# A change to a kernel

A Trainium2 kernel in raw Bass. Each change is traced through the code before it is run; then its result is given, and at the end why.

## The inputs

The reference program's inputs, by name, type and shape:

~~~text
x: float32 [16, 128, 128]
cond_1024: float32 [16, 128]
L0_cond_Wx: float32 [128, 512]
L0_cond_Wh: float32 [128, 512]
L0_cond_b: float32 [512]
L0_attn_Wq: float32 [128, 16, 64]
L0_attn_Wkv_down: float32 [128, 32]
L0_attn_Wk_up: float32 [32, 16, 64]
L0_attn_Wv_up: float32 [32, 16, 64]
L0_attn_Wout: float32 [16, 64, 128]
L0_cond2_Wz: float32 [256, 128]
L0_cond2_bz: float32 [128]
L0_cond2_Wr: float32 [256, 128]
L0_cond2_br: float32 [128]
L0_cond2_Wh: float32 [256, 128]
L0_cond2_bh: float32 [128]
L0_cond2_Wp: float32 [128, 128]
L0_cond2_bp: float32 [128]
L0_ffn_gate_w: float32 [8, 128]
L0_ffn_w1: float32 [8, 128, 512]
L0_ffn_b1: float32 [8, 512]
L0_ffn_w2: float32 [8, 512, 128]
L0_ffn_b2: float32 [8, 128]
~~~

## The kernel

This version passes the check below. Parts that the changes do not touch are left out, as marked.

~~~python
import numpy as np
import concourse.bass as bass
from concourse import mybir
from contextlib import ExitStack
B, T, D = 16, 128, 128
H, HD, LD = 16, 64, 32
E, F = 8, 512
# ... lines 8 to 92 stand in the diff
    bf16 = mybir.dt.bfloat16
    ALU = mybir.AluOpType
    ACT = mybir.ActivationFunctionType
    AX = mybir.AxisListType
    ctx = ExitStack()
    with ctx:
        def sb(name, shape, dt=f32):
            return ctx.enter_context(nc.sbuf_tensor(name, shape, dt))
# ... lines 101 to 104 left out
        ident = sb("ident", [128, 128])
        ident16 = sb("ident16", [128, 128], bf16)
# ... lines 107 to 110 left out
        cmask = sb("cmask", [128, 4, TB], bf16)
        bias = sb("bias", [128, 2, 128])
        biasP = sb("biasP", [128, 2, 128], bf16)
        b1 = sb("b1", [128, E, FC])
# ... lines 115 to 117 left out
        still = sb("still", [128, 512], bf16)
# ... lines 119 to 127 left out
        Wvo = sb("Wvo", [128, HG, D])
# ... lines 129 to 138 left out
        w1hi = sb("w1hi", [128, E, F], f16)
        w1lo = sb("w1lo", [128, E, F], f16)
        w2 = sb("w2", [128, E, FC, D])
        xT = sb("xT", [128, T * B])
        x1T = sb("x1T", [128, T * B])
# ... lines 144 to 162 left out
        latlo = sb("latlo", [128, B, T], f16)
        latNhi = sb("latNhi", [128, B, LD + 1], f16)
# ... lines 165 to 177 stand in the diff
        Wout = early[:, 2048:4096].rearrange("p (h d) -> p h d", h=H)
        WkT = early[:, 4096:4608].rearrange("p (h c) -> p h c", h=H)
        WvT = early[:, 4608:5120].rearrange("p (h c) -> p h c", h=H)
# ... lines 181 to 186 left out
        gt = sb("gt", [128, 2, E, E])
        rank = sb("rank", [128, 2, E])
        den = sb("den", [128, 2, E])
# ... lines 190 to 196 stand in the diff
        pS = pb("pS", [128, 512])
        pV = pb("pV", [128, 512])
        pC = pb("pC", [128, 512])
        pH = [pb(f"pH{n}", [128, 512]) for n in range(2)]
        pY = pb("pY", [128, 512])
# ... lines 202 to 255 left out
        lat_done = sem("lat_done")
        lat_split = sem("lat_split")
        latn_done = sem("latn_done")
        q_mm = sem("q_mm")
        q_hi = sem("q_hi")
        q_lo = sem("q_lo")
        qbd_done = sem("qbd_done")
        s_mm = sem("s_mm")
        mx_done = sem("mx_done")
        exp_done = sem("exp_done")
        pt_mm = sem("pt_mm")
        pt_done = sem("pt_done")
        pt_split = sem("pt_split")
        o_mm = sem("o_mm")
        rs_done = sem("rs_done")
        on_done = sem("on_done")
        ot_done = sem("ot_done")
        proj_mm = sem("proj_mm")
        x1_done = sem("x1_done")
# ... lines 275 to 281 left out
        route = [sem(f"route{n}") for n in range(2)]
        up_mm = sem("up_mm")
        gelu = sem("gelu")
        down_mm = sem("down_mm")
        acc_done = sem("acc_done")
        stored = [sem(f"stored{n}") for n in range(6)]
        block = ctx.enter_context(nc.Block())
        def whole(t):
            return t[tuple(slice(None) for _ in t.shape)]
        GATE = (slice(0, 3), slice(3, 4))
# ... lines 292 to 302 stand in the diff
            return TB * (p + 1)
        @block.sync
        def _(sp):
# ... lines 306 to 323 left out
            for i in range(NG):
                m, tg = visit_of(i)
                sp.wait_ge(acc_done, ORDER[(m, E - 1, tg)] + 1)
                row = (2 + i) * TOK
# ... lines 328 to 334 stand in the diff
        def _(pool):
            pool.memset(whole(bias), 0.0).then_inc(cleared, 1)
# ... lines 337 to 355 left out
            def split_latents(G):
                c = slice(GS * G, GS * G + GS)
                pool.wait_ge(lat_done, G + 1)
                pool.tensor_copy(lathi[:, :, c], latT[:, :, c]).then_inc(lat_split, 1)
                pool.wait_ge(lat_split, 2 * G + 1)
                pool.tensor_tensor(latlo[:, :, c], latT[:, :, c], lathi[:, :, c], ALU.subtract).then_inc(lat_split, 1)
                pool.wait_ge(lat_split, 2 * G + 2)
# ... lines 363 to 369 stand in the diff
                    pool.wait_ge(s_mm, n - 1)
# ... lines 371 to 377 stand in the diff
                pool.wait_ge(r_cmp, 2 * n + 1)
                pool.tensor_tensor(e, e, tri[:, :, :], ALU.mult).then_inc(r_rank, 1)
# ... lines 380 to 394 left out
        def _(pe):
            def mm(o, lhsT, rhs, start=False, stop=True):
                return nc.tensor.matmul(o, lhsT=lhsT, rhs=rhs, start=start, stop=stop, skip_group_check=True)
            def flat(t):
# ... lines 399 to 415 stand in the diff
                mm(pL[:, :, :, :].rearrange("p g s b -> p (g s b)"), biasP[:, 0, :], ind[:, :], start=True)
                if G == 0:
                    pe.wait_ge(set_lwx, 2)
                    pe.wait_ge(loaded_x0, 16)
                if G == 1:
                    pe.wait_ge(loaded_x, 16)
                for g in range(4):
                    mm(pL[:, g, :, :].rearrange("p s b -> p (s b)"), lWx[:, g, :], xT[:, G * TOK:(G + 1) * TOK])
# ... lines 424 to 435 left out
            def lat_q(G, k):
                hi, lo = (flat(t[:, GS * G + 1:GS * G + GS + 1, :]) for t in (hhi, hlo))
                pe.wait_ge(l_lo, GS * G + GS)
                if G == 0:
                    pe.wait_ge(set_kvd, 2)
# ... lines 441 to 492 stand in the diff
                if routed:
                    pe.wait_ge(r_copy, 2 * routed)
            def values(n, k):
                p, u = divmod(n, NU)
                pe.wait_ge(pt_split, n + 1)
# ... lines 498 to 521 stand in the diff
                    pe.wait_ge(set_gru, 8)
# ... lines 523 to 529 stand in the diff
            def g_step(t):
                s = t % GS
                if t % 4 == 0:
                    pe.wait_ge(g_p, t // 4 + 1)
                    for g in range(2):
                        last = mm(pG[:, g, s, :], gW1[:, g, :], gp)
# ... lines 536 to 544 left out
            def g_candidate(t):
                pe.wait_ge(g_rh, t + 1)
                W = gW1 if t % 4 == 0 else gW2
                mm(pG[:, 2, t % GS, :], W[:, 2, :], gRZ[:, 0, :]).then_inc(g_cand, 1)
            def g_propagate(t):
                pe.wait_ge(g_h, t + 1)
                mm(pG[:, 3, (t + 1) % GS, :], gWp[:, :], g8[:, t, :]).then_inc(g_prop, 1)
# ... lines 552 to 600 stand in the diff
                        last = mm(Y, hid[:, e % NHID, c, TOK * tg:TOK * (tg + 1)], w2[:, e, c, :])
                    last.then_inc(down_mm, 1)
# ... lines 603 to 609 left out
            for k in range(STEPS):
                t, g = k, k - LAG
                prop = 0 <= g < T - 1 and g % 4 == 3
# ... lines 613 to 626 stand in the diff
                if 0 <= g < T:
# ... lines 628 to 657 stand in the diff
                        last = mm(pH[0][:, LD * h:LD * (h + 1)], WqT[:, h, :], WkT[:, h, :], start=(h % 8 == 0))
                    last.then_inc(fold_qk, 1)
                if k in (4, 5):
                    for h in range(8 * (k - 4), 8 * (k - 3)):
                        q, hg = h % HQ, h // HQ
                        last = mm(pH[1][32 * q:32 * q + 32, D * hg:D * (hg + 1)], WvT[:, h, :], Wout[:, h, :], start=True)
                    last.then_inc(fold_vo, 1)
# ... lines 665 to 671 stand in the diff
        def _(act):
            A = nc.scalar.activation
            act.dma_start(whole(h0T), a["h0T"]).then_inc(loaded_h, 16)
            act.dma_start(xT[:, 0:TOK], a["xT"][:, 0:TOK]).then_inc(loaded_x0, 16)
# ... lines 676 to 689 left out
            def setup(k):
# ... lines 691 to 721 left out
                if k in (14, 15):
                    c = slice(512 * (k - 14), 512 * (k - 13))
                    act.wait_ge(set_b2lo, k - 11)
                    A(b2P[96:128, c], b2[96:128, c], ACT.Copy).then_inc(set_b2, 1)
                if k in W1_STEP:
# ... lines 727 to 741 stand in the diff
                act.wait_ge(mx_done, n + 1)
                if n == 0:
                    act.wait_ge(cleared, NCLEAR)
# ... lines 745 to 778 stand in the diff
                if t < T:
# ... lines 780 to 790 stand in the diff
                if t < T:
# ... lines 792 to 805 stand in the diff
        def _(dve):
            V = nc.vector
            V.memset(whole(still), 0.0).then_inc(set_still, 1)
# ... lines 809 to 831 left out
            def setup(k):
# ... lines 833 to 856 left out
                if k == 6:
                    V.tensor_copy(cmask[:, :, :], mask32[:, :].unsqueeze(1).to_broadcast([128, 4, TB])).then_inc(set_mask, 1)
            def lat_copy(G):
                dve.wait_ge(lat_mm, G + 1)
                if G == 0:
# ... lines 862 to 892 stand in the diff
                V.reciprocal(rs[:, :].unsqueeze(2), V_[:, :, LD:LD + 1]).then_inc(rs_done, 1)
            def normalise(n):
                dve.wait_ge(rs_done, n + 1)
# ... lines 896 to 913 stand in the diff
                h = n % 2
                dve.wait_ge(r_mm, n + 1)
                V.tensor_copy(lg[:, h, :], pV[:, 256:256 + E]).then_inc(r_copy, 1)
# ... lines 917 to 919 left out
            def route_first(n):
                h, at = n % 2, 10 * (n // 2)
                dve.wait_ge(r_copy, 2 * n + 1)
                V.tensor_reduce(lmax[:, h, :], lg[:, h, :], AX.X, ALU.max).then_inc(route[h], 1)
                li, lj = lg[:, h, :].unsqueeze(2).to_broadcast([128, E, E]), lg[:, h, :].unsqueeze(1).to_broadcast([128, E, E])
                V.tensor_tensor(eq[:, h, :, :], lj, li, ALU.is_equal).then_inc(r_cmp, 1)
                V.tensor_tensor(gt[:, h, :, :], lj, li, ALU.is_gt).then_inc(r_cmp, 1)
                dve.wait_ge(route[h], at + 1)
                V.tensor_scalar(low[:, h, :], lg[:, h, :], lmax[:, h, 0:1], None, ALU.subtract).then_inc(r_low, 1)
            def route_soft(n):
                h, at = n % 2, 10 * (n // 2)
                dve.wait_ge(r_th, n + 1)
                V.tensor_scalar(den[:, h, :], th[:, h, :], -1.0, 1.0, ALU.mult, ALU.add).then_inc(route[h], 1)
                dve.wait_ge(route[h], at + 2)
                V.reciprocal(den[:, h, :], den[:, h, :]).then_inc(route[h], 1)
                dve.wait_ge(route[h], at + 3)
                V.scalar_tensor_tensor(ex[:, h, :], th[:, h, :], 1.0, den[:, h, :], ALU.add, ALU.mult).then_inc(route[h], 1)
            def route_pick(n):
                h, at = n % 2, 10 * (n // 2)
                dve.wait_ge(route[h], at + 4)
                V.tensor_reduce(sums[:, h, 0:1], ex[:, h, :], AX.X, ALU.add).then_inc(route[h], 1)
                dve.wait_ge(r_rank, 2 * n + 2)
                V.tensor_reduce(rank[:, h, :], gt[:, h, :, :], AX.X, ALU.add).then_inc(r_ranked, 1)
                dve.wait_ge(r_ranked, n + 1)
                V.scalar_tensor_tensor(picked[:, h, :], rank[:, h, :], 2.0, ex[:, h, :], ALU.is_lt, ALU.mult).then_inc(route[h], 1)
                dve.wait_ge(route[h], at + 6)
                V.tensor_reduce(sums[:, h, 1:2], picked[:, h, :], AX.X, ALU.add).then_inc(route[h], 1)
            def route_gates(n):
                m, tg = visit_of(n)
                h, at = n % 2, 10 * (n // 2)
                dve.wait_ge(route[h], at + 7)
                V.scalar_tensor_tensor(sums[:, h, 2:3], sums[:, h, 0:1], 1.0e-9, sums[:, h, 1:2], ALU.mult, ALU.add).then_inc(route[h], 1)
# ... lines 952 to 983 stand in the diff
                if 0 <= g < T:
                    at = T if g % 4 == 0 else g - 1
                    prev, last = g8[:, at, :], T + 1
                    dve.wait_ge(g_tanh, g + 1)
# ... lines 988 to 999 stand in the diff
                    dve.wait_ge(g_b, g + 1)
                    keep = -SH / 2 if g % 4 == 0 else -0.5
                    V.scalar_tensor_tensor(ghi[:, g, :], gA[:, :], keep, gB[:, :], ALU.mult, ALU.add).then_inc(g_hi, 1)
# ... lines 1003 to 1011 left out
                if t < T:
                    dve.wait_ge(l_mul, t + 1)
# ... lines 1014 to 1023 stand in the diff
                    V.tensor_tensor(hfull[:, :], oK[:, :], lC[:, :], ALU.mult).then_inc(l_h, 1)
                    dve.wait_ge(l_h, t + 1)
                    V.tensor_tensor(hlo[:, t + 1, :], hfull[:, :], hhi[:, t + 1, :], ALU.subtract).then_inc(l_lo, 1)
# ... lines 1027 to 1043 stand in the diff
    x = {k: np.asarray(v) for k, v in inputs.items()}
# ... lines 1045 to 1047 left out
    cols = np.arange(4 * TOK) // TOK
# ... lines 1049 to 1086 left out
~~~

## The check

Each version is built for the chip and then run in the instruction-level simulator with its race detector on. The run must end, and the outputs must be finite and agree with the reference within bounds. A version can fail by a data race, a semaphore race, a deadlock, NaN or inf, wrong values, a read of memory that it has not written, or a refusal by the build. The simulator fills memory that was never written with NaN and refuses most reads of bytes that still belong to an earlier tile. The race detector takes semaphore waits and drains, with what follows from them, as order. Queue order serves between TensorE's matmuls and transposes, except in the row-tile case below; on another engine it does not order a compute instruction's write after an earlier compute instruction's read, whatever the distance. It also counts as data races, when nothing orders them, two engines on one PSUM bank and 32-partition quadrant, reads included; two matmuls from different row tiles of one tiling mode into one bank and quadrant; and two Pool instructions in which different Q7 cores both read or both write the same 16 partitions, the cores being counted from each operand's start partition. A wait on an engine's compute instruction covers its earlier compute instructions. Most reads of SBUF or PSUM bytes last written under another tensor's name are refused, padding included.

## Change 1, to the kernel above

~~~diff
--- before.py
+++ after.py
@@ -8,85 +8,96 @@
 GS = 8
 TOK = GS * B
 NG = T // GS
-TB = 16
+TB = 8
 NBLK = T // TB
 HQ = 4
 HG = H // HQ
-NU = B // 2
+NU = B // 4
 FC = F // 128
 NEG = -1.0e30
 SH = 256.0
 SW = 256.0
 SP = SH * SW
 W1_STEP = (17, 18, 19, 20, 21, 22, 23, 25)
-LAG = 30
+LAG = 18
 LAST = T + LAG
-O_S, O_T, O_V = 2, 4, 5
-O_P = (10, 13)
-NVIS = NBLK + 1
-WARM_END = 42
+O_S, O_T, O_V, O_P = 2, 4, 5, 9
+WARM_END = 30
 FOLDS = (2, 3, 4, 5)
 NHID = 8
-UPS = tuple(42 + e for e in range(E))
-DOWNS = ((46, "A", (0, 0)), (47, "A", (1, 0)), (48, "B", (2, 0)), (49, "A", (3, 0)), (50, "A", (4, 0)), (50, "B", (0, 1)),
-         (51, "A", (1, 1)), (51, "B", (2, 1)), (52, "A", (3, 1)), (52, "B", (4, 1)), (53, "B", (5, 0)), (54, "B", (5, 1)),
-         (55, "B", (6, 0)), (57, "B", (6, 1)), (59, "B", (7, 0)), (60, "B", (7, 1)))
+STEPS = LAST + 8
+TILES = [[0]] + [[2 * m - 1, 2 * m] for m in range(1, 7)] + [[13], [14], [15]]
+NVIS = len(TILES)
+UPS_ONE = (0, 0, 1, 1, 2, 2, 3, 3)
+UPS_TWO = (30, 31, 32, 33, 38, 39, 40, 41)
+FIRST_UP = {0: 30, 7: LAST - 8, 8: LAST - 4, 9: LAST}
+DOWNS_TWO = ((34, "A", 0, 0), (34, "B", 0, 1), (35, "A", 1, 0), (35, "B", 1, 1), (36, "A", 2, 0), (36, "B", 2, 1),
+             (37, "B", 3, 0), (38, "B", 3, 1), (42, "A", 4, 0), (42, "B", 4, 1), (43, "A", 5, 0), (43, "B", 5, 1),
+             (44, "A", 6, 0), (44, "B", 6, 1), (45, "B", 7, 0), (46, "B", 7, 1))
+DOWNS_FIRST = ((34, "A"), (34, "B"), (35, "A"), (35, "B"), (36, "A"), (36, "B"), (37, "B"), (38, "B"))
 def unit_at(k, o):
     q, u = divmod(k - o, TB)
     return NU * (q - 1) + u if u < NU and 1 <= q <= NBLK else None
-def half_at(k):
-    for h, o in enumerate(O_P):
-        q, r = divmod(k - o, TB)
-        if r == 0 and 1 <= q <= NBLK:
-            return 2 * (q - 1) + h
-    return None
+def period_at(k):
+    q, r = divmod(k - O_P, TB)
+    return q - 1 if r == 0 and 1 <= q <= NBLK else None
 def latents_at(k):
     return k // GS - 1 if k % GS == 0 and GS <= k <= T else None
 def visit_of(i):
-    return (i + 1) // 2, 0 if i == 0 else (i - 1) % 2
-def tiles_of(m):
-    return [i for i in (2 * m - 1, 2 * m) if 0 <= i < NG]
-def route_step(i):
-    m, tg = visit_of(i)
-    return LAST if i == NG - 1 else TB * m + (30 if i < 2 * m else 44 if 0 < i < NG - 2 else 38)
+    return [(m, tiles.index(i)) for m, tiles in enumerate(TILES) if i in tiles][0]
 def route_stages(i):
-    at = route_step(i)
-    return (at, at + 1, at + 2, at + 2, at + 2) if i >= NG - 2 else (at + 1, at + 2, at + 3, at + 4, at + 5)
-def up_step(m, e):
-    return LAST + e if m == NVIS - 1 else 150 + e if m == NVIS - 2 else TB * m + UPS[e]
+    at = GS * i + (26 if i < NG - 1 else 25)
+    if i > 12:
+        return at, at + 1, at + 2, at + 3, at + 3
+    return at, at + 1, at + 2, at + 6, at + 8
+def up_tasks():
+    tasks = {}
+    for m, tiles in enumerate(TILES):
+        for e in range(E):
+            if len(tiles) == 1:
+                tasks.setdefault((FIRST_UP[m] + UPS_ONE[e], e % 2), []).append((m, e, (0, 1, 2, 3)))
+            else:
+                for half in range(2):
+                    tasks.setdefault((2 * TB * m + UPS_TWO[e], half), []).append((m, e, (2 * half, 2 * half + 1)))
+    return tasks
 def down_groups():
     groups = {}
-    for m in range(NVIS):
-        n = len(tiles_of(m))
-        if m == NVIS - 1:
+    for m, tiles in enumerate(TILES):
+        if len(tiles) == 2:
+            for at, slot, e, tg in DOWNS_TWO:
+                if m == 6 and e == 7:
+                    at, slot = 45, "AB"[tg]
+                groups.setdefault((2 * TB * m + at, slot), []).append((m, e, tg))
+        else:
             for e in range(E):
-                groups.setdefault((LAST + 3 + e, "A"), []).append((m, e, 0))
-        elif m == NVIS - 2:
-            for e in range(E):
-                groups.setdefault((up_step(m, e) + 3, "A"), []).extend((m, e, tg) for tg in range(n))
-        else:
-            for at, slot, (e, tg) in DOWNS:
-                if tg < n:
-                    groups.setdefault((TB * m + at, slot), []).append((m, e, tg))
+                at, slot = DOWNS_FIRST[e] if m == 0 else (FIRST_UP[m] + 4 + e // 2, "AB"[e % 2])
+                groups.setdefault((at, slot), []).append((m, e, 0))
     return groups
-ROUTES = {route_step(i): i for i in range(NG)}
-FIRST, THS, SOFT, PICK, GATES = ({route_stages(i)[n]: i for i in range(NG)} for n in range(5))
-UP_AT = {}
-for _m in range(NVIS):
-    for _e in range(E):
-        UP_AT.setdefault(up_step(_m, _e), []).append((_m, _e))
+ROUTES, FIRST, SOFT, PICK, GATES = ({route_stages(i)[n]: i for i in range(NG)} for n in range(5))
+UPS = up_tasks()
+UP_NO, GELUS = {}, {}
+for _at in sorted(UPS):
+    for _m, _e, _chunks in UPS[_at]:
+        UP_NO[(_m, _e, _at[1])] = len(UP_NO)
+        GELUS[(_m, _e, _at[1])] = (sum(len(c) for at in UPS for m, e, c in UPS[at] if at < _at)) + len(_chunks)
 DOWN_AT = down_groups()
 ORDER = {}
 for _at in sorted(DOWN_AT):
     for _d in DOWN_AT[_at]:
         ORDER[_d] = len(ORDER)
-STEP_OF = {ORDER[_d]: _at for (_at, _slot), _ds in DOWN_AT.items() for _d in _ds}
-STEPS = LAST + 3 + E
-def turned_at(k):
-    n = unit_at(k, O_T)
-    return (n, "C" if n % NU == NU - 1 else "H") if n is not None else None
+def gelus_before(k, half=None):
+    done = [GELUS[(m, e, h)] for (at, h), ups in UPS.items() if at < k and half in (None, h) for m, e, c in ups]
+    return max(done, default=0)
+def gelus_of(m, e):
+    return max(n for (vm, ve, h), n in GELUS.items() if (vm, ve) == (m, e))
+def downs_before(k, slot):
+    return max([ORDER[d] + 1 for (at, sl), ds in DOWN_AT.items() if sl == slot and at < k for d in ds], default=0)
+def count(at, upto):
+    return len([k for k in range(upto) if at(k) is not None])
+TO_GELU = [k for k, half in UPS if half == 0 and (k - 1, 0) not in UPS]
+TO_EXP = [TB + O_S] + [k + 1 for k, half in UPS if half == 0 and (k + 1, 0) not in UPS and k < T]
 def slots_used(m, tg):
-    return len([n for n in range(m) if n % 3 == m % 3 and tg < len(tiles_of(n))])
+    return len([n for n in range(m) if n % 3 == m % 3 and tg < len(TILES[n])])
 def build(nc, a, out):
     f32 = mybir.dt.float32
     f16 = mybir.dt.float16
@@ -165,13 +176,13 @@
         latNlo = sb("latNlo", [128, B, LD + 1], f16)
         qh = sb("qh", [128, 2, 2, B, HG, TB], f16)
         qbd = sb("qbd", [128, 2, 2, 4, HQ, 32], f16)
-        mx = sb("mx", [128, 4])
+        mx = sb("mx", [128, 2, 4])
         P = sb("P", [128, 2, 4, 128])
         PThi = sb("PThi", [128, 2, 4, 128], f16)
         PTlo = sb("PTlo", [128, 2, 4, 128], f16)
         rs = sb("rs", [128, 4])
         On = sb("On", [128, 4, LD])
-        OT = sb("OT", [128, 2, 4, 4, 32])
+        OT = sb("OT", [128, 2, NU, 4, 32])
         hid = sb("hid", [128, NHID, FC, 2 * TOK])
         early = hid[0:HD, :, :, :].rearrange("p s c t -> p (s c t)")
         WqT = early[:, 0:2048].rearrange("p (h d) -> p h d", h=H)
@@ -190,7 +201,7 @@
         ex = sb("ex", [128, 2, E])
         picked = sb("picked", [128, 2, E])
         sums = sb("sums", [128, 2, 4])
-        gates = sb("gates", [128, 2, 2, E])
+        gates = sb("gates", [128, 3, 2, E])
         acc = sb("acc", [128, 3, 2, D])
         pL = pb("pL", [128, 4, GS, B])
         pG = pb("pG", [128, 4, GS, B])
@@ -292,11 +303,11 @@
         HALVES = (0.5, 1.0)
         NCLEAR = 12
         PARTS = (0, 64, 96)
-        def S_of(L):
-            return pS[:, :].rearrange("p (j t) -> p j t", j=4)[:, :, 0:L]
+        def S_of(L, n):
+            return (pS if n % 2 else pH[0])[:, :].rearrange("p (j t) -> p j t", j=4)[:, :, 0:L]
         V_ = pV[:, 0:256].rearrange("p (j c) -> p j c", j=4)
-        def seq(t, p, h):
-            return t[:, :].rearrange("p (t b) -> p t b", b=B)[:, TB * p:TB * (p + 1), 8 * h:8 * h + 8].rearrange("p t b -> p b t")
+        def seq(t, p):
+            return t[:, :].rearrange("p (t b) -> p t b", b=B)[:, TB * p:TB * (p + 1), :].rearrange("p t b -> p b t")
         def bank_of(slot):
             return pV if slot == "A" else pY
         def keys(p):
@@ -328,7 +339,7 @@
                 sp.dma_start(out[row:row + TOK, :], acc[:, m % 3, tg, :]).then_inc(stored[2 * (m % 3) + tg], 16)
             for m in range(NVIS - 3, NVIS):
                 for tg in range(2):
-                    used = slots_used(m, tg) + (tg < len(tiles_of(m)))
+                    used = slots_used(m, tg) + (tg < len(TILES[m]))
                     if used:
                         sp.wait_ge(stored[2 * (m % 3) + tg], 16 * used)
         @block.gpsimd
@@ -363,7 +374,7 @@
             def spread_queries(n):
                 p, u = divmod(n, NU)
                 if u == 0:
-                    pool.wait_ge(q_lo, 4 * (2 * p + 2))
+                    pool.wait_ge(q_lo, HG * (p + 1))
                 if n == 0:
                     pool.wait_ge(cleared, NCLEAR)
                 if n >= 2:
@@ -371,7 +382,7 @@
                 for q in range(HQ):
                     r = slice(32 * q, 32 * q + 32)
                     pool.tensor_copy(qbd[r, n % 2, :, :, q, :],
-                                     qh[r, p % 2, :, 2 * u:2 * u + 2, :, :].rearrange("p l b (g c) t -> p l (b g) (c t)", g=2)).then_inc(qbd_done, 1)
+                                     qh[r, p % 2, :, 4 * u:4 * u + 4, :, :].rearrange("p l b g t -> p l b (g t)")).then_inc(qbd_done, 1)
                 pool.wait_ge(qbd_done, HQ * (n + 1))
             def rank_experts(n):
                 e, g = eq[:, n % 2, :, :], gt[:, n % 2, :, :]
@@ -399,17 +410,7 @@
                 return t.rearrange("p a b -> p (a b)")
             def keep_warm(k, n):
                 for _ in range(n):
-                    mm((pY if k < 8 else pH[0])[:, :], still[:, 0:128], still[:, :], start=True)
-            def before_c(k):
-                nq = len([j for j in range(k) if latents_at(j) is not None])
-                npj = len([j for j in range(k) if half_at(j) is not None])
-                turned = [turned_at(j)[0] for j in range(k) if turned_at(j) is not None and turned_at(j)[1] == "C"]
-                if nq:
-                    pe.wait_ge(q_lo, 4 * nq)
-                if npj:
-                    pe.wait_ge(x1_done, npj)
-                if turned:
-                    pe.wait_ge(pt_split, turned[-1] + 1)
+                    mm((pY if k < 8 else pH[1])[:, :], still[:, 0:128], still[:, :], start=True)
             def l_fill(G):
                 if G:
                     pe.wait_ge(l_tanh, GS * G)
@@ -441,52 +442,51 @@
                     pe.wait_ge(set_qk, 1)
                     pe.wait_ge(set_qklo, 1)
                 before = [ORDER[d] for (j, slot), ds in DOWN_AT.items() if slot == "B" and j < k for d in ds]
+                if downs_before(k, "B"):
+                    pe.wait_ge(acc_done, downs_before(k, "B"))
                 if G:
                     pe.wait_ge(lat_done, G)
-                if before:
-                    pe.wait_ge(acc_done, max(before) + 1)
                 M = pY[:, 3 * TOK:4 * TOK]
                 mm(M, Wkvdhi[:, :], hi, start=True)
                 mm(M, Wkvdhi[:, :], lo)
                 mm(M, Wkvdlo[:, :], hi).then_inc(lat_mm, 1)
-                before_c(k)
+                if count(lambda j: unit_at(j, O_T), k):
+                    pe.wait_ge(pt_split, count(lambda j: unit_at(j, O_T), k))
                 for g in range(HG):
                     Y, heads = pC[:, TOK * g:TOK * (g + 1)], slice(128 * g, 128 * (g + 1))
                     mm(Y, Wqkhi[:, heads], hi, start=True)
                     mm(Y, Wqkhi[:, heads], lo)
                     last = mm(Y, Wqklo[:, heads], hi)
                 last.then_inc(q_mm, 1)
-            def scores(n):
+            def scores(n, k):
                 p, u = divmod(n, NU)
-                L = keys(p)
+                L, S4 = keys(p), S_of(keys(p), n)
                 if n == 0:
                     pe.wait_ge(set_mask, 2)
-                pe.wait_ge(lat_split, 2 * (2 * p + 2))
+                pe.wait_ge(lat_split, 2 * (p + 1))
                 pe.wait_ge(qbd_done, HQ * (n + 1))
-                if n:
-                    pe.wait_ge(exp_done, 4 * n)
-                mm(S_of(L)[:, :, L - TB:L], ident16[:, :], cmask[:, :, :], start=True)
+                if n >= 2:
+                    pe.wait_ge(exp_done, 4 * (n - 1))
+                if n % 2:
+                    if count(period_at, k):
+                        pe.wait_ge(x1_done, count(period_at, k))
+                elif gelus_before(k, 0):
+                    pe.wait_ge(gelu, gelus_before(k, 0))
+                mm(S4[:, :, L - TB:L], ident16[:, :], cmask[:, :, :], start=True)
                 for j in range(4):
-                    b = 2 * u + j // 2
-                    S = S_of(L)[:, j, :]
+                    b = 4 * u + j
+                    S = S4[:, j, :]
                     mm(S, flat(qbd[:, n % 2, 0, j, :, :]), lathi[:, b, 0:L])
                     mm(S, flat(qbd[:, n % 2, 0, j, :, :]), latlo[:, b, 0:L])
                     last = mm(S, flat(qbd[:, n % 2, 1, j, :, :]), lathi[:, b, 0:L])
                 last.then_inc(s_mm, 1)
-            def turn_probs(n, k):
+            def turn_probs(n):
                 pe.wait_ge(exp_done, 4 * (n + 1))
-                if turned_at(k)[1] == "C":
-                    before_c(k)
-                    bank = pC
-                else:
-                    if n:
-                        pe.wait_ge(pt_split, n)
-                    ups = len([at for at in UP_AT if at < k])
-                    if ups:
-                        pe.wait_ge(gelu, 4 * ups)
-                    bank = pH[1]
+                pe.wait_ge(q_lo, HG * (n // NU + 1))
+                if n:
+                    pe.wait_ge(pt_split, n)
                 for j in range(4):
-                    last = nc.tensor.transpose(bank[:, 128 * j:128 * (j + 1)], P[:, n % 2, j, :], ident[:, :])
+                    last = nc.tensor.transpose(pC[:, 128 * j:128 * (j + 1)], P[:, n % 2, j, :], ident[:, :])
                 last.then_inc(pt_mm, 1)
             def copied(k):
                 routed = len([j for j in ROUTES if j < k])
@@ -498,24 +498,25 @@
                 pe.wait_ge(latn_done, 2 * (p + 1))
                 if n:
                     pe.wait_ge(on_done, n)
-                before = [ORDER[d] for (j, slot), ds in DOWN_AT.items() if slot == "A" and j < k for d in ds]
-                if before:
-                    pe.wait_ge(acc_done, max(before) + 1)
+                if downs_before(k, "A"):
+                    pe.wait_ge(acc_done, downs_before(k, "A"))
                 copied(k)
                 for j in range(4):
-                    b = 2 * u + j // 2
+                    b = 4 * u + j
                     mm(V_[:, j, 0:LD + 1], PThi[:, n % 2, j, :], latNhi[:, b, :], start=(j == 0))
                     mm(V_[:, j, 0:LD + 1], PThi[:, n % 2, j, :], latNlo[:, b, :])
                     last = mm(V_[:, j, 0:LD + 1], PTlo[:, n % 2, j, :], latNhi[:, b, :])
                 last.then_inc(o_mm, 1)
-            def project(hh, k):
-                pe.wait_ge(ot_done, 4 * (hh + 1))
-                if hh == 0:
+            def project(p):
+                pe.wait_ge(ot_done, NU * (p + 1))
+                if p == 0:
                     pe.wait_ge(set_vo, 1)
-                before_c(k)
+                else:
+                    pe.wait_ge(x1_done, p)
+                pe.wait_ge(exp_done, 4 * NU * (p + 1))
                 for g in range(HG):
-                    o = OT[:, hh % 2, :, :, :].rearrange("p u (b g) (c t) -> p u b g c t", g=2, c=2)[:, :, :, g // 2, g % 2, :]
-                    last = mm(pC[:, 0:TOK], Wvo[:, g, :], o.rearrange("p u b t -> p (u b) t"), start=(g == 0))
+                    o = OT[:, p % 2, :, :, TB * g:TB * (g + 1)].rearrange("p u j t -> p (u j) t")
+                    last = mm(pS[:, 0:TOK], Wvo[:, g, :], o, start=(g == 0))
                 last.then_inc(proj_mm, 1)
             def g_fill(G):
                 if G == 0:
@@ -523,7 +524,7 @@
                     pe.wait_ge(set_gbias, 6)
                 else:
                     pe.wait_ge(g_c, GS * G)
-                pe.wait_ge(x1_done, 2 * (G // 2) + 2)
+                pe.wait_ge(x1_done, G + 1)
                 mm(pG[:, :, :, :].rearrange("p g s b -> p (g s b)"), biasP[:, 1, :], ind[:, :], start=True)
                 for g in range(3):
                     mm(pG[:, g, :, :].rearrange("p s b -> p (s b)"), gWx[:, g, :], x1T[:, G * TOK:(G + 1) * TOK])
@@ -552,49 +553,43 @@
             def route_x(n, k):
                 pe.wait_ge(g_h, GS * (n + 1))
                 copied(k)
-                units = len([j for j in range(k + 1) if unit_at(j, O_V) is not None])
-                before = [ORDER[d] for (j, slot), ds in DOWN_AT.items() if slot == "A" and j <= k for d in ds]
-                pe.wait_ge(on_done, units)
-                if before:
-                    pe.wait_ge(acc_done, max(before) + 1)
+                pe.wait_ge(on_done, count(lambda j: unit_at(j, O_V), k + 1))
+                if downs_before(k + 1, "A"):
+                    pe.wait_ge(acc_done, downs_before(k + 1, "A"))
                 mm(pV[:, 256:256 + E], flat(g8[:, GS * n:GS * (n + 1), :]), gateW[:, :], start=True)
                 nc.tensor.transpose(pV[:, 384:512], x1T[:, n * TOK:(n + 1) * TOK], ident[:, :]).then_inc(r_mm, 1)
-            def expert_up(m, e, cp, k):
-                n = 2 * (E * m + e) + cp
-                turned = [turned_at(j)[0] for j in range(k + 1) if turned_at(j) is not None and turned_at(j)[1] == "H"]
-                if cp == 1 and turned:
-                    pe.wait_ge(pt_split, turned[-1] + 1)
-                if n == 0:
+            def expert_up(m, e, half, chunks, k):
+                if UP_NO[(m, e, half)] == 0:
                     pe.wait_ge(set_w1, E)
-                tiles = tiles_of(m)
+                tiles = TILES[m]
                 W = len(tiles) * TOK
                 pe.wait_ge(g_lo, GS * (tiles[-1] + 1))
-                if n >= 2:
-                    pe.wait_ge(gelu, 2 * (n - 1))
+                if gelus_before(k, half):
+                    pe.wait_ge(gelu, gelus_before(k, half))
+                if half == 0 and count(lambda j: unit_at(j, O_S), k):
+                    pe.wait_ge(exp_done, 4 * count(lambda j: unit_at(j, O_S), k - 1))
                 hi, lo = (flat(t[:, GS * tiles[0]:GS * (tiles[-1] + 1), :]) for t in (ghi, glo))
-                for c in range(2):
-                    Y, cols = pH[cp][:, 256 * c:256 * c + W], slice(128 * (2 * cp + c), 128 * (2 * cp + c + 1))
-                    mm(Y, w1hi[:, e, cols], hi, start=(c == 0))
+                for at, c in enumerate(chunks):
+                    Y, cols = pH[half][:, W * at:W * (at + 1)], slice(128 * c, 128 * (c + 1))
+                    mm(Y, w1hi[:, e, cols], hi, start=(at == 0))
                     mm(Y, w1hi[:, e, cols], lo)
                     last = mm(Y, w1lo[:, e, cols], hi)
                 last.then_inc(up_mm, 1)
             def experts_down(k, slot):
                 for at, (m, e, tg) in enumerate(DOWN_AT[(k, slot)]):
                     n = ORDER[(m, e, tg)]
-                    pe.wait_ge(gelu, 4 * (E * m + e + 1))
+                    pe.wait_ge(gelu, gelus_of(m, e))
                     if n == 0:
                         pe.wait_ge(set_b2, 6)
                         pe.wait_ge(set_ones, 4)
                     if at == 0:
-                        before = [ORDER[d] for (j, sl), ds in DOWN_AT.items() if sl == slot and j < k for d in ds]
-                        if before:
-                            pe.wait_ge(acc_done, max(before) + 1)
-                        units = len([j for j in range(k) if unit_at(j, O_V) is not None])
+                        if downs_before(k, slot):
+                            pe.wait_ge(acc_done, downs_before(k, slot))
                         if slot == "A":
-                            pe.wait_ge(on_done, units)
+                            pe.wait_ge(on_done, count(lambda j: unit_at(j, O_V), k))
                             copied(k)
                         else:
-                            pe.wait_ge(lat_done, len([j for j in range(k + 1) if latents_at(j) is not None]))
+                            pe.wait_ge(lat_done, count(latents_at, k + 1))
                     Y = bank_of(slot)[:, D * at:D * (at + 1)]
                     mm(Y, onesP[:, :], b2P[:, D * e:D * (e + 1)], start=(at == 0))
                     for c in range(FC):
@@ -613,14 +608,14 @@
                 if 0 <= g < T:
                     g_step(g)
                 if unit_at(k, O_T) is not None:
-                    turn_probs(unit_at(k, O_T), k)
+                    turn_probs(unit_at(k, O_T))
                 if unit_at(k, O_V) is not None:
                     values(unit_at(k, O_V), k)
                 elif LAG <= k < WARM_END:
                     keep_warm(k, 3)
-                if half_at(k) is not None and k % TB == O_P[1]:
-                    project(half_at(k), k)
-                if latents_at(k) is not None and k % TB == 0:
+                if period_at(k) is not None:
+                    project(period_at(k))
+                if latents_at(k) is not None:
                     lat_q(latents_at(k), k)
                 if (k, "A") in DOWN_AT:
                     experts_down(k, "A")
@@ -628,30 +623,23 @@
                     g_candidate(g)
                 if t < T:
                     l_step(t)
+                for m, e, chunks in UPS.get((k, 0), []):
+                    expert_up(m, e, 0, chunks, k)
                 if (g + 1) % GS == 0 and 0 <= g + 1 < T:
                     g_fill((g + 1) // GS)
-                    if prop:
-                        g_propagate(g)
-                    prop = False
-                for m, e in UP_AT.get(k, []):
-                    expert_up(m, e, 0, k)
-                if prop and k in UP_AT:
+                if prop and ((k, 0) in UPS or (g + 1) % GS == 0):
                     g_propagate(g)
                     prop = False
                 if (k, "B") in DOWN_AT:
                     experts_down(k, "B")
                 if prop:
                     g_propagate(g)
-                if latents_at(k) is not None and k % TB != 0:
-                    lat_q(latents_at(k), k)
-                if half_at(k) is not None and k % TB != O_P[1]:
-                    project(half_at(k), k)
+                if t % GS == GS - 1 and t + 1 < T:
+                    l_fill((t + 1) // GS)
+                for m, e, chunks in UPS.get((k, 1), []):
+                    expert_up(m, e, 1, chunks, k)
                 if k in ROUTES:
                     route_x(ROUTES[k], k)
-                if t % GS == GS - 1 and t + 1 < T:
-                    l_fill((t + 1) // GS)
-                for m, e in UP_AT.get(k, []):
-                    expert_up(m, e, 1, k)
                 if k in (2, 3):
                     pe.wait_ge(loaded_fold, 4 * 16)
                     for h in range(8 * (k - 2), 8 * (k - 1)):
@@ -665,7 +653,7 @@
                 if k < WARM_END:
                     keep_warm(k, 0 if k in FOLDS else 2)
                 if unit_at(k, O_S) is not None:
-                    scores(unit_at(k, O_S))
+                    scores(unit_at(k, O_S), k)
                 if k < LAG:
                     keep_warm(k, 0 if k in FOLDS else 2)
         @block.scalar
@@ -727,15 +715,14 @@
                     e = W1_STEP.index(k)
                     act.wait_ge(loaded_moe, 4 * 16)
                     A(w1hi[:, e, :], w1[:, e, :], ACT.Copy, scale=SW).then_inc(set_w1hi, 1)
-                if k == 20:
+                if k == 12:
                     act.wait_ge(loaded_h, 16)
                     A(gp, h0T[:, :], ACT.Copy).then_inc(g_p, 1)
-            def q_copy(G):
-                par, t0 = (G // 2) % 2, GS * (G % 2)
-                act.wait_ge(q_mm, G + 1)
-                if G >= 4:
-                    act.wait_ge(qbd_done, HQ * NU * (G // 2 - 1))
-                A(qh[:, par, 0, :, :, t0:t0 + GS], pC[:, :].rearrange("p (g s b) -> p b g s", g=HG, b=B),
+            def q_copy(p):
+                act.wait_ge(q_mm, p + 1)
+                if p >= 2:
+                    act.wait_ge(qbd_done, HQ * NU * (p - 1))
+                A(qh[:, p % 2, 0, :, :, :], pC[:, :].rearrange("p (g s b) -> p b g s", g=HG, b=B),
                   ACT.Copy, scale=1.0 / SP).then_inc(q_hi, 1)
             def exps(n):
                 L = keys(n // NU)
@@ -745,34 +732,33 @@
                 if n >= 2:
                     act.wait_ge(pt_mm, n - 1)
                 for j in range(4):
-                    A(P[:, n % 2, j, 0:L], S_of(L)[:, j, :], ACT.Exp, bias=mx[:, j:j + 1]).then_inc(exp_done, 1)
-            def pt_copy(n, k):
+                    A(P[:, n % 2, j, 0:L], S_of(L, n)[:, j, :], ACT.Exp, bias=mx[:, n % 2, j:j + 1]).then_inc(exp_done, 1)
+            def pt_copy(n):
                 act.wait_ge(pt_mm, n + 1)
                 if n >= 2:
                     act.wait_ge(o_mm, n - 1)
-                bank = pC if turned_at(k)[1] == "C" else pH[1]
-                A(PThi[:, n % 2, :, :].rearrange("p j q -> p (j q)"), bank[:, :], ACT.Copy, scale=SH).then_inc(pt_done, 1)
-            def activate(m, e, cp):
-                n = 2 * (E * m + e) + cp
+                A(PThi[:, n % 2, :, :].rearrange("p j q -> p (j q)"), pC[:, :], ACT.Copy, scale=SH).then_inc(pt_done, 1)
+            def activate(m, e, half, chunks):
+                n = UP_NO[(m, e, half)]
                 act.wait_ge(up_mm, n + 1)
                 if n == 0:
                     act.wait_ge(loaded_moe, 4 * 16)
-                if cp == 0 and E * m + e >= NHID:
-                    act.wait_ge(down_mm, max(ORDER[(m - 1, e, tg)] for tg in range(len(tiles_of(m - 1)))) + 1)
-                W = TOK * len(tiles_of(m))
-                for c in range(2):
-                    A(hid[:, e % NHID, 2 * cp + c, 0:W], pH[cp][:, 256 * c:256 * c + W], ACT.Gelu,
-                      bias=b1[:, e, 2 * cp + c:2 * cp + c + 1], scale=1.0 / SP).then_inc(gelu, 1)
+                if m:
+                    act.wait_ge(down_mm, max(ORDER[(m - 1, e, tg)] for tg in range(len(TILES[m - 1]))) + 1)
+                W = TOK * len(TILES[m])
+                for at, c in enumerate(chunks):
+                    A(hid[:, e % NHID, c, 0:W], pH[half][:, W * at:W * (at + 1)], ACT.Gelu,
+                      bias=b1[:, e, c:c + 1], scale=1.0 / SP).then_inc(gelu, 1)
             for k in range(STEPS):
                 t, g = k, k - LAG
                 if 0 <= g < T:
                     act.wait_ge(g_rz, g + 1)
                     A(gT[:, :, :], pG[:, 0:2, g % GS, :], ACT.Tanh, scale=1.0 / SP).then_inc(g_tanh, 1)
-                for m, e in UP_AT.get(k - 1, []):
-                    activate(m, e, 0)
-                early = unit_at(k, O_T) is not None and k >= LAG and k - 1 not in UP_AT
+                for m, e, chunks in UPS.get((k - 1, 0), []):
+                    activate(m, e, 0, chunks)
+                early = unit_at(k, O_T) is not None and k >= LAG and (k - 1, 0) not in UPS
                 if early:
-                    pt_copy(unit_at(k, O_T), k)
+                    pt_copy(unit_at(k, O_T))
                 if 0 <= g < T:
                     act.wait_ge(g_cand, g + 1)
                     A(gC[:, :], pG[:, 2, g % GS, :], ACT.Tanh, scale=1.0 / SP).then_inc(g_c, 1)
@@ -780,11 +766,11 @@
                     act.wait_ge(l_gates, t + 1)
                     A(lT[:, 0:4, :], pL[:, :, t % GS, :], ACT.Tanh, scale=1.0 / SP).then_inc(l_tanh, 1)
                 if unit_at(k, O_T) is not None and not early:
-                    pt_copy(unit_at(k, O_T), k)
+                    pt_copy(unit_at(k, O_T))
                 if unit_at(k - 1, O_S) is not None:
                     exps(unit_at(k - 1, O_S))
-                for m, e in UP_AT.get(k - 1, []):
-                    activate(m, e, 1)
+                for m, e, chunks in UPS.get((k - 1, 1), []):
+                    activate(m, e, 1, chunks)
                 if 0 <= g < T - 1 and g % 4 == 3:
                     act.wait_ge(g_prop, g // 4 + 1)
                     A(gp, pG[:, 3, (g + 1) % GS, :], ACT.Tanh, scale=1.0 / SP).then_inc(g_p, 1)
@@ -792,14 +778,14 @@
                     act.wait_ge(l_c, t + 1)
                     A(lC[:, :], lT[:, 4, :], ACT.Tanh, scale=0.5).then_inc(l_tc, 1)
                 setup(k)
-                if k % TB == O_S + NU and TB < k < T + 2 * TB:
+                if k in TO_GELU:
                     A(spare[:, 0:1], still[:, 0:1], ACT.Gelu)
-                if k % TB == O_S and k <= T + O_S:
+                if k in TO_EXP:
                     A(spare[:, 1:2], still[:, 0:1], ACT.Exp)
                 if latents_at(k) is not None:
                     q_copy(latents_at(k))
-                if k in THS:
-                    n = THS[k]
+                if k in FIRST:
+                    n = FIRST[k]
                     act.wait_ge(r_low, n + 1)
                     A(th[:, n % 2, :], low[:, n % 2, :], ACT.Tanh, scale=0.5).then_inc(r_th, 1)
         @block.vector
@@ -862,31 +848,29 @@
                     dve.wait_ge(cleared, NCLEAR)
                 V.tensor_scalar(latT[:, :, GS * G:GS * G + GS], pY[:, 3 * TOK:4 * TOK].rearrange("p (s b) -> p b s", b=B),
                                 1.0 / SP, None, ALU.mult).then_inc(lat_done, 1)
-            def q_rest(G, groups):
-                par, t0 = (G // 2) % 2, GS * (G % 2)
-                dve.wait_ge(q_hi, G + 1)
-                for g in groups:
-                    V.scalar_tensor_tensor(qh[:, par, 1, :, g, t0:t0 + GS],
+            def q_rest(p):
+                dve.wait_ge(q_hi, p + 1)
+                for g in range(HG):
+                    V.scalar_tensor_tensor(qh[:, p % 2, 1, :, g, :],
                                            pC[:, TOK * g:TOK * (g + 1)].rearrange("p (s b) -> p b s", b=B), 1.0 / SP,
-                                           qh[:, par, 0, :, g, t0:t0 + GS], ALU.mult, ALU.subtract).then_inc(q_lo, 1)
+                                           qh[:, p % 2, 0, :, g, :], ALU.mult, ALU.subtract).then_inc(q_lo, 1)
             def turn_latents(p, whole_t, turned):
-                j = p // 2
+                j = p // 4
                 rows = slice(32 * j, 32 * j + 32)
-                dve.wait_ge(lat_split, 2 * (2 * p + 2))
+                dve.wait_ge(lat_split, 2 * (p + 1))
                 if p:
                     dve.wait_ge(o_mm, NU * p)
                 V.transpose(turned[rows, :, 0:LD], whole_t[rows, :, 32 * j:32 * j + 32]).then_inc(latn_done, 1)
             def maximum(n):
                 dve.wait_ge(s_mm, n + 1)
-                if n:
-                    dve.wait_ge(exp_done, 4 * n)
-                V.tensor_reduce(mx[:, :], S_of(keys(n // NU)), AX.X, ALU.max, negate=True).then_inc(mx_done, 1)
-            def pt_rest(n, k):
+                if n >= 2:
+                    dve.wait_ge(exp_done, 4 * (n - 1))
+                V.tensor_reduce(mx[:, n % 2, :], S_of(keys(n // NU), n), AX.X, ALU.max, negate=True).then_inc(mx_done, 1)
+            def pt_rest(n):
                 dve.wait_ge(pt_done, n + 1)
                 if n >= 2:
                     dve.wait_ge(o_mm, n - 1)
-                bank = pC if turned_at(k)[1] == "C" else pH[1]
-                V.scalar_tensor_tensor(PTlo[:, n % 2, :, :].rearrange("p j q -> p (j q)"), bank[:, :], SH,
+                V.scalar_tensor_tensor(PTlo[:, n % 2, :, :].rearrange("p j q -> p (j q)"), pC[:, :], SH,
                                        PThi[:, n % 2, :, :].rearrange("p j q -> p (j q)"), ALU.mult, ALU.subtract).then_inc(pt_split, 1)
             def invert(n):
                 dve.wait_ge(o_mm, n + 1)
@@ -896,18 +880,17 @@
                 V.tensor_tensor(On[:, :, :], V_[:, :, 0:LD], rs[:, :].unsqueeze(2).to_broadcast([128, 4, LD]),
                                 ALU.mult).then_inc(on_done, 1)
             def turn_values(n):
-                hh, u = divmod(n, 4)
+                p, u = divmod(n, NU)
                 dve.wait_ge(on_done, n + 1)
-                if hh >= 2:
-                    dve.wait_ge(proj_mm, hh - 1)
-                V.transpose(OT[:, hh % 2, u, :, :], On[:, :, :]).then_inc(ot_done, 1)
-            def add_x(hh):
-                p, h = divmod(hh, 2)
-                dve.wait_ge(proj_mm, hh + 1)
-                if hh == 0:
+                if p >= 2:
+                    dve.wait_ge(proj_mm, p - 1)
+                V.transpose(OT[:, p % 2, u, :, :], On[:, :, :]).then_inc(ot_done, 1)
+            def add_x(p):
+                dve.wait_ge(proj_mm, p + 1)
+                if p == 0:
                     dve.wait_ge(loaded_x, 16)
                     dve.wait_ge(loaded_x0, 16)
-                V.tensor_tensor(seq(x1T, p, h), pC[:, 0:TOK].rearrange("p (b t) -> p b t", b=8), seq(xT, p, h),
+                V.tensor_tensor(seq(x1T, p), pS[:, 0:TOK].rearrange("p (b t) -> p b t", b=B), seq(xT, p),
                                 ALU.add).then_inc(x1_done, 1)
             def route_copy(n):
                 m, tg = visit_of(n)
@@ -952,32 +935,35 @@
                 dve.wait_ge(route[h], at + 8)
                 V.reciprocal(sums[:, h, 3:4], sums[:, h, 2:3]).then_inc(route[h], 1)
                 dve.wait_ge(route[h], at + 9)
-                V.tensor_scalar(gates[:, m % 2, tg, :], picked[:, h, :], sums[:, h, 3:4], None, ALU.mult).then_inc(route[h], 1)
+                V.tensor_scalar(gates[:, m % 3, tg, :], picked[:, h, :], sums[:, h, 3:4], None, ALU.mult).then_inc(route[h], 1)
             def combine(k, slot):
                 dve.wait_ge(down_mm, ORDER[DOWN_AT[(k, slot)][-1]] + 1)
                 for at, (m, e, tg) in enumerate(DOWN_AT[(k, slot)]):
                     if e == 0:
-                        i = tiles_of(m)[tg]
+                        i = TILES[m][tg]
                         dve.wait_ge(route[i % 2], 10 * (i // 2 + 1))
                         dve.wait_ge(r_copy, 2 * (i + 1))
                     else:
                         dve.wait_ge(acc_done, ORDER[(m, e - 1, tg)] + 1)
-                    V.scalar_tensor_tensor(acc[:, m % 3, tg, :], bank_of(slot)[:, D * at:D * (at + 1)], gates[:, m % 2, tg, e:e + 1],
+                    V.scalar_tensor_tensor(acc[:, m % 3, tg, :], bank_of(slot)[:, D * at:D * (at + 1)], gates[:, m % 3, tg, e:e + 1],
                                            acc[:, m % 3, tg, :], ALU.mult, ALU.add).then_inc(acc_done, 1)
             def between(k):
                 if unit_at(k, O_T) is not None:
-                    pt_rest(unit_at(k, O_T), k)
+                    pt_rest(unit_at(k, O_T))
                 if unit_at(k, O_V) is not None:
                     normalise(unit_at(k, O_V))
                     turn_values(unit_at(k, O_V))
+                if k in GATES:
+                    route_gates(GATES[k])
                 if (k, "A") in DOWN_AT:
                     combine(k, "A")
-                for stage, part in ((FIRST, route_first), (SOFT, route_soft), (PICK, route_pick), (GATES, route_gates)):
-                    if k in stage and stage[k] < NG - 2:
-                        part(stage[k])
-                if TB < k <= T + O_S + 1 and k % TB == O_S:
+                if k in FIRST:
+                    route_first(FIRST[k])
+                if k in SOFT:
+                    route_soft(SOFT[k])
+                if k % TB == 1 and TB < k <= T + 1:
                     turn_latents(k // TB - 1, lathi, latNhi)
-                if TB < k <= T + O_S + 1 and k % TB == O_S + 1:
+                if k % TB == 2 and TB < k <= T + 2:
                     turn_latents(k // TB - 1, latlo, latNlo)
             for k in range(STEPS):
                 t, g = k, k - LAG
@@ -988,12 +974,18 @@
                     V.scalar_tensor_tensor(gRZ[:, :, :], gT[:, :, :], 1.0, g8[:, at:last + 1:last - at, :],
                                            ALU.add, ALU.mult).then_inc(g_rh, 1)
                     V.scalar_tensor_tensor(gA[:, :], gT[:, 1, :], -1.0, prev, ALU.add, ALU.mult).then_inc(g_a, 1)
-                if latents_at(k) is not None and k % TB == 0:
+                if (k - 1, "B") in DOWN_AT:
+                    combine(k - 1, "B")
+                if latents_at(k) is not None:
                     lat_copy(latents_at(k))
+                if latents_at(k - 1) is not None:
+                    q_rest(latents_at(k - 1))
+                if period_at(k) is not None:
+                    add_x(period_at(k))
                 if unit_at(k - 1, O_S) is not None:
                     maximum(unit_at(k - 1, O_S))
-                if half_at(k) is not None and k % TB == O_P[1]:
-                    add_x(half_at(k))
+                if k in PICK:
+                    route_pick(PICK[k])
                 if 0 <= g < T:
                     dve.wait_ge(g_c, g + 1)
                     V.tensor_tensor(gB[:, :], gRZ[:, 1, :], gC[:, :], ALU.mult).then_inc(g_b, 1)
@@ -1014,10 +1006,6 @@
                     V.scalar_tensor_tensor(lT[:, 4, :], lP[:, 1, :], 0.5, lP[:, 0, :], ALU.mult, ALU.add).then_inc(l_c, 1)
                 if k >= LAG:
                     between(k)
-                if latents_at(k - 1) is not None:
-                    q_rest(latents_at(k - 1), range(HG) if k % TB == 1 else range(0, HG // 2))
-                if latents_at(k - 2) is not None and k % TB != 2:
-                    q_rest(latents_at(k - 2), range(HG // 2, HG))
                 if t < T:
                     dve.wait_ge(l_tc, t + 1)
                     V.tensor_tensor(hhi[:, t + 1, :], oK[:, :], lC[:, :], ALU.mult).then_inc(l_hi, 1)
@@ -1027,17 +1015,9 @@
                 setup(k)
                 if k < LAG:
                     between(k)
-                if half_at(k) is not None and k % TB != O_P[1]:
-                    add_x(half_at(k))
-                if latents_at(k) is not None and k % TB != 0:
-                    lat_copy(latents_at(k))
                 if k in ROUTES:
                     route_copy(ROUTES[k])
-                for stage, part in ((FIRST, route_first), (SOFT, route_soft), (PICK, route_pick), (GATES, route_gates)):
-                    if k in stage and stage[k] >= NG - 2:
-                        part(stage[k])
-                if (k, "B") in DOWN_AT:
-                    combine(k, "B")
+            combine(STEPS - 1, "B")
 def kernel(**inputs):
     import concourse.bacc as _bacc
     from concourse.bass_utils import run_bass_kernel_spmd as _run
~~~

### Trace

1. The diff, hunk by hunk:
- Constants: TB 16→8, NU 8→4, LAG 30→18, one projection per period; `TILES`, `UPS`, `DOWN_AT`, `UP_NO`, `GELUS` are new schedules.
- Buffers: `mx` two slots, `OT` `[128,2,4,4,32]` (same size), `gates` three slots, smaller `qh`, `cmask`.
- Banks: scores alternate `pH[0]`/`pS`; projection moves from `pC` to `pS`; probability transposes always use `pC`; `keep_warm` from k=8 moves from `pH[0]` to `pH[1]`.
- Pool: `q_lo` wait 4(p+1), four batches per unit.
- PE: waits for `lat_q`, `scores`, `turn_probs`, `values`, `project`, `g_fill`, `route_x`, `expert_up`, `experts_down`; loop order.
- ACT: `gp` at k=12, `q_copy`, `exps`, `activate(half)`.
- DVE: `q_rest`, `turn_latents`, `maximum`, `add_x`, gate slots, placement of `combine`, last `combine(STEPS-1, "B")`.

2. Shapes. Score rows are (q, g, t) = 4·4·8 = 128, and j selects b = 4u+j. `qh[r, p%2, :, 4u:4u+4]` with (g t) merged is [32,2,4,32], equal to `qbd[r, n%2, :, :, q, :]`. `OT` has (g t) innermost, and `TB*g:TB*(g+1)` selects group g, so the output columns are (u j t) = b·8+t = 128. `seq` gives [128,16,8]. They match.

3. `pC`. At k=8(p+1) `lat_q` waits `pt_split` for all earlier units (k=16: 4). `turn_probs` waits `q_lo` ≥ 4(p+1) and `pt_split` ≥ n. `pt_rest` waits `pt_done`, so `pt_split` also covers the ACT read; `q_lo` likewise covers `q_hi`. Closed. `qh` parity: `q_copy(2)` waits `qbd_done` 16, which is period 0. Good.

4. `pH[0]`. Even n has scores at k mod 8 = 2 or 4. Half 0 ups stand at 30..33 and 38..41 (mod 8 = 6,7,0,1), offset by 16m. At k=30 the wait is `exp_done` for scores at steps below 29, so it includes step 28 (even n); step 29 is odd and lies in `pS`. Could that omission race? No, the omitted unit is in another bank. Scores at 34 wait `gelus_before(34, 0)`. `scores(n)` waits `exp_done` 4(n-1), freeing the bank of n-2, and `exps` follows `mx_done`, so the DVE read is covered as well.

5. `pS`. `project(p)` at 8p+17 waits `exp_done` 16(p+1), all of that period's scores (last at 8p+13). The next odd score is at 8p+19; it waits `x1_done` ≥ p+1, so `add_x` has read the bank. `project` waits `ot_done` 4(p+1), last incremented at step 8p+16. `OT[p%2]` is rewritten after `proj_mm` ≥ p-1. Closed.

6. `mx[n%2]` is rewritten by `maximum(n)` after `exp_done` 4(n-1), which is the end of n-2's exponentials. `P[n%2]` waits `pt_mm` n-1. Good.

7. `turn_latents(p)` at steps 8p+9 and 8p+10 reads columns 32j..32j+31, j=p//4. Can Pool's next split overwrite them during the read? Pool waits `lat_done` p+2, whose `lat_copy` runs at DVE step 8p+16, after both transposes; the wait covers earlier DVE instructions. The write to `latNhi` follows `o_mm` ≥ 4p; the last such `values` is at 8p+8. At p=0 the block holds 24 unsplit columns instead of 16, and whether they were filled is decided by clears left out; the old code already read half of such a block. Keys above L have zero P if P is among the clears waited for by `exps(0)`.

8. `g_fill(G)` at k=8G+17 waits `x1_done` G+1; `project(G)` and `add_x(G)` are at that same step and earlier in their queues. G=0: k=17; G=15: k=137, also `period_at(137)=15`. `set_gru` and `set_gbias` producers are partly left out; if one needed PE progress past step 17 it would hang. `b2` finishes at 14 and 15 while `gp` moves to 12 ahead of g=0 at k=18. `set_w1` at 18..26 precedes the ups at 30.
Group 3 propagation still follows `g_fill` when g%8=7.

9. Expert counters. Keys are unique: m=0 at 30..33 per half, m=1 at 46..49 and 54..57, m=6 at 126..129 and 134..137, m=7 at 138..141, m=9 at 146..149. PE issues half 0 then half 1, ACT activates in that same order one step later, so `UP_NO` and `GELUS` follow queue order. `(30,0)` gives 4, `(30,1)` gives 8, `(46,0)` gives 34. `gelus_of(1,0)` is the larger half's count, 36. An up at k waits for step k-1's activation of its own half, which ACT reaches at step k without needing that up.

10. `hid` reuse: `activate(8,0)` at step 143 waits for down (7,0), on PE at 142. `activate` for (7,6),(7,7) at 142 waits for (6,6) at 140 and (6,7) at 141. (9,7) at 150 waits for (8,7) at 149. No cycle.

11. Downs. DVE combines A(k) in `between(k)`, B(k) early in step k+1, then A(k+1), so the order of `acc_done` equals `ORDER`. `lat_q(k)` waits for B downs before k; `combine(k-1,"B")` precedes `lat_copy` at DVE step k. `experts_down` B waits for `lat_done` through k. The last key (153,B) is served by the added final `combine`, as STEPS-1=153. All lengths close.

12. Routes. Tile i: route 8i+26, first +1, soft +2, pick +6, gates +8. i=0 gates at 34, before `combine(34,"A")` in the same `between`. i=2m gates at 16m+34, where m's downs start. i=15: 145,146,147,148,148, downs from 150; PICK stands before GATES in the step. `route_copy(145)` precedes `route_first(146)`. On PE, `route_x` waits A downs including k, combined in `between(k)` before `route_copy`.

13. `gates[m%3]`: DVE queue order does not protect the rewrite. For m=3, tg=0 the write is at 74, and m=1's combines, at 50 to 63, waited `acc_done` above every m=0 count. For m=9 at 148, m=7's combines did so over m=6. Closed. `acc` slot 0 at route 145 depends on the store after (6,7,0) at 141; `slots_used(9,0)=3` fits, though the waiting line is left out.

14. `keep_warm` writes `pH[1]` from k=8, while `fold_vo` fills `pH[1]` at k=4,5. Is its reader finished? `project` waits `set_vo` only at 17. The reader's step is left out. The `l_lo` ≥ 8 wait in `lat_q(0)` covers DVE setup through step 6, and ACT setup through step 6 by way of `l_tc`. A copy in setup 7 or later would not be covered by it. The printed lines show no failure.

15. Weighing. Banks, counters and tails close in every printed place. The riskiest visible new access is a score in `pH[0]` against expert ups, closed by `pe.wait_ge(gelu, gelus_before(k, 0))` and the `exp_done` wait. What remains open is the unseen reader of `pH[1]` against the moved warm-up, and the setup timing at k=17. A pass is forecast, with a data race as the main alternative.

Verdict before the run: it passes the check (chance of passing: 73 in 100).

### Result

The version passed the check.

## Why change 1 passed

A near version deadlocked:

~~~text
DeadlockException: Deadlock detected!
simulate(): machine quiescent with 31 timeline(s) still parked — deadlock:
  core 0 I-109: parked on SemWait { wait: SyncWait { sync_type: semaphore, id: 185, ant_name: Some("acc_done"), wait_mode: sem_ge_imm, wait_value: Some(120), wait_reg: None }, receive_overhead_ns: 0 }
  core 0 I-11846: parked on SemWait { wait: SyncWait { sync_type: semaphore, id: 175, ant_name: Some("r_low"), wait_mode: sem_ge_imm, wait_value: Some(16), wait_reg: None }, receive_overhead_ns: 8 }
[cut]
~~~

From that version to this one:

~~~diff
--- before.py
+++ after.py
@@ -47,7 +47,7 @@
     return [(m, tiles.index(i)) for m, tiles in enumerate(TILES) if i in tiles][0]
 def route_stages(i):
-    at = GS * i + 26
+    at = GS * i + (26 if i < NG - 1 else 25)
     if i > 12:
-        return at, at + (1 if i < NG - 1 else 0), at + 2 - (i == NG - 1), at + 3 - (i == NG - 1), at + 3
+        return at, at + 1, at + 2, at + 3, at + 3
     return at, at + 1, at + 2, at + 6, at + 8
 def up_tasks():
~~~

The easiest place to break was the shortened route of the last tile. In one DVE step, `between(k)` runs `route_first` before the step's end runs `route_copy`. `route_first(15)` waits for `r_copy` 31, and the increment that reaches it comes from `route_copy(15)`. `route_stages(15)` now gives 145, 146, 147, 148, 148, so the copy is queued at step 145 and its reader at 146. PICK and GATES share 148, but `route_pick` stands before `between(k)`.

The near version gave 146, 146, 147, 148, 149. With ROUTES and FIRST both at 146, DVE met `dve.wait_ge(r_copy, 2 * n + 1)` ahead of the only instruction that could satisfy it. `r_low` never reached 16, which is the parked wait of `act.wait_ge(r_low, n + 1)`. The parked `acc_done` 120 is likely the store of tile 14: its last down stands at step 149, which DVE never reached. The deciding rule comes from the code: a queue cannot pass a wait whose increment stands later in that queue.

Starting at 145 is possible because g = 127 also falls there, and its `g_h` update precedes `route_copy` on DVE.

On a chip. No chip run of this version is shown, and a pass in the simulator leaves that open.

The trace in hindsight. The forecast was right. Step 12 decided it: "`route_copy(145)` precedes `route_first(146)`", with PICK before GATES at 148; step 15 ranked another access as riskiest. Step 12 is false in "Tile i: route 8i+26, first +1, soft +2, pick +6, gates +8": tiles 13 and 14 use +3 and +3. Step 4 is false in "Half 0 ups stand at 30..33 and 38..41 (mod 8 = 6,7,0,1)": m=7 stands at 138..141, residues 2 to 5, harmless since scores end at 133. Steps 7, 8, 13 and 14 leaned on left-out lines; the pass settles the `pH[1]` reader, the set-up timing and the `acc` store wait for the simulator only.

To carry over. When a software-pipelined schedule is compressed so that two stages share a step, check within each engine's queue that the instruction making the increment stands before the wait for it, especially for the special-cased last tile.
